# A change to a kernel

A Trainium2 kernel in raw Bass. Each change is traced through the code before it is run; then its result is given, and at the end why.

## The inputs

From the reference program:

~~~python
kernel_name = 'mk_gnn_preln_d2_gnn_r8_310ea3'
~~~

The reference program's inputs, by name, type and shape:

~~~text
x: float32 [6250, 64]
src: int32 [206250]
dst: int32 [206250]
L0_gnn_W1: float32 [64, 128]
L0_gnn_b1: float32 [128]
L0_gnn_W2: float32 [128, 128]
L0_gnn_b2: float32 [128]
L0_gnn_W3: float32 [128, 128]
L0_gnn_b3: float32 [128]
L0_gnn_W4: float32 [128, 64]
L0_gnn_b4: float32 [64]
L1_gnn_WM1: float32 [64, 128]
L1_gnn_bM1: float32 [128]
L1_gnn_WM2: float32 [128, 128]
L1_gnn_bM2: float32 [128]
L1_gnn_WM3: float32 [128, 64]
L1_gnn_bM3: float32 [64]
L1_gnn_WU1: float32 [128, 128]
L1_gnn_bU1: float32 [128]
L1_gnn_WU2: float32 [128, 128]
L1_gnn_bU2: float32 [128]
L1_gnn_WU3: float32 [128, 64]
L1_gnn_bU3: float32 [64]
~~~

## The kernel

This version passes the check below. Parts that the changes do not touch are left out, as marked.

~~~python
import numpy as np
import concourse.bass as bass
from concourse import mybir
from contextlib import ExitStack
FP32 = mybir.dt.float32
BF16 = mybir.dt.bfloat16
I32 = mybir.dt.int32
ALU = mybir.AluOpType
ACT = mybir.ActivationFunctionType
AX = mybir.AxisListType
P = 128
N = 6250
E = 206250
F = 64
H = 128
NW = -(-N // P)
NWP = -(-NW // 4) * 4
NB4 = NWP // 4
NT = -(-E // (P * P))
NCH = -(-E // P)
J = 38
COLS = NT * P + 40
XM = J - 1
# ... lines 24 to 30 stand in the diff
RB = 8192
FAR = 64 * P
SKIP = NT * P
KEPT = 64
assert J * P < RB and NW <= 64
class Phase:
    def __init__(self, nc, tag):
        self.nc, self.tag, self.ctx, self.sems = nc, tag, ExitStack(), []
    def sb(self, name, shape, dt=FP32):
        return self.ctx.enter_context(self.nc.sbuf_tensor(f"{self.tag}_{name}", shape, dt))
    def ps(self, name, shape, dt=FP32):
        return self.ctx.enter_context(self.nc.psum_tensor(f"{self.tag}_{name}", shape, dt))
    def sem(self, name):
        self.sems.append(self.ctx.enter_context(self.nc.semaphore(f"{self.tag}_{name}")))
        return self.sems[-1]
# ... lines 46 to 55 left out
def group_pairs(eng, row):
    return eng.value_load(row[0:1, 2 * NW:2 * NW + 1], min_val=NW // 2 - 2, max_val=GMAX // 2 - 2) + 2
def sort_edges(nc, tag, src, dst, dram, row, left):
    with ExitStack() as ctx:
        def sb(name, shape, dt):
            return ctx.enter_context(nc.sbuf_tensor(name, shape, dt))
        key = sb("key", [P, COLS], FP32)
# ... lines 63 to 65 left out
        tri = sb("tri", [P, P], BF16)
        ones = sb("ones", [P, P], BF16)
# ... lines 68 to 71 left out
        minus64w = sb("minus64w", [P, NW], FP32)
        with Phase(nc, "columns") as ph:
            tmp = ph.sb
            srow = tmp("srow", [P, NT, P], I32)
            drow = tmp("drow", [P, NT, P], I32)
            bits = tmp("bits", [P, NT, P], I32)
            hi = tmp("hi", [P, NT, P], I32)
            rows = [tmp(n, [P, NT, P], FP32) for n in ("key_row", "tile_row", "slow_row", "dlow_row")]
            dhi = tmp("dhi", [P, NT, P], FP32)
            dmax = tmp("dmax", [P, NT], FP32)
            dmin = tmp("dmin", [P, NT], FP32)
            cid1 = tmp("cid1", [P, NT], FP32)
            wgrid = tmp("wgrid", [P, NW, NT], FP32)
            hit = tmp("hit", [P, 2, NW, NT], FP32)
# ... lines 86 to 88 left out
            steps = tmp("steps", [NW, NCH // J + 1], FP32)
# ... lines 90 to 99 left out
            step = ph.sem("vector_steps")
# ... lines 101 to 111 left out
            with nc.Block() as block:
# ... lines 113 to 134 left out
                def _(pool):
                    nc.gpsimd.memset(drow[:, NT - 1, :], FAR).then_inc(padded, 1)
                    nc.gpsimd.memset(srow[:, NT - 1, :], 0).then_inc(padded, 1)
# ... lines 138 to 141 left out
                    nc.gpsimd.iota(minus64w[:, :], [[-64, NW]], 0, 0, **kw).then_inc(consts, 1)
                    nc.gpsimd.iota(cid1[:, :], [[P, NT]], 1, 1, **kw).then_inc(consts, 1)
                    nc.gpsimd.iota(wgrid[:, :, :], [[1, NW], [0, NT]], 0, 0, **kw).then_inc(consts, 1)
                    nc.gpsimd.iota(steps[:, :], [[J, NCH // J + 1]], 0, 0, **kw).then_inc(consts, 1)
# ... lines 146 to 149 left out
                    nc.gpsimd.memset(low[:, :, NT * P:COLS], 0.0).then_inc(consts, 1)
                @block.vector
                def _(dve):
                    done = [0]
                    def link(ins):
                        done[0] += 1
                        ins.then_inc(step, 1)
                        dve.wait_ge(step, done[0])
# ... lines 158 to 171 left out
                    link(v.tensor_scalar(hi[:, :, :], drow[:, :, :], 127, None, ALU.bitwise_and))
                    link(v.tensor_scalar(dlow_row[:, :, :], hi[:, :, :], 1.0, None, ALU.add))
                    rows_done = done[0]
                    assert rows_done == ROWS_DONE
                    v.tensor_reduce(dmax[:, :], dhi[:, :, :], AX.X, ALU.max)
                    link(v.tensor_reduce(dmin[:, :], dhi[:, :, :], AX.X, ALU.min))
                    wide = [P, NW, NT]
                    v.tensor_tensor(hit[:, 0, :, :], dmax[:, None, :].broadcast_to(wide), wgrid[:, :, :], ALU.is_ge)
                    link(v.tensor_tensor(hit[:, 1, :, :], dmin[:, None, :].broadcast_to(wide), wgrid[:, :, :], ALU.is_le))
                    link(v.tensor_scalar(dmax[:, :], cid1[:, :], float(-1 - NT * P), None, ALU.add))
                    v.tensor_tensor(hit[:, 0, :, :], hit[:, 0, :, :], dmax[:, None, :].broadcast_to(wide), ALU.mult)
                    link(v.tensor_tensor(hit[:, 1, :, :], hit[:, 1, :, :], cid1[:, None, :].broadcast_to(wide), ALU.mult))
                    v.tensor_reduce(ends[:, 0, :], hit[:, 0, :, :], AX.X, ALU.min)
                    link(v.tensor_reduce(ends[:, 1, :], hit[:, 1, :, :], AX.X, ALU.max))
                    assert done[0] == ENDS_DONE
                    for t in range(NT):
# ... lines 188 to 190 left out
                        v.tensor_copy(key[:, c], b[:, 0, :])
# ... lines 192 to 196 left out
                    link(v.tensor_scalar(span[:, 0:1], span[:, 0:1], float(NT * P), None, ALU.add))
                    link(v.tensor_tensor(span[:, 2:3], span[:, 1:2], span[:, 0:1], ALU.subtract))
                    link(v.tensor_scalar(stepped[:, :], steps[:, :], span[:, 2:3], None, ALU.is_lt))
                    link(v.tensor_reduce(span[:, 3:4], stepped[:, :], AX.X, ALU.add))
# ... lines 201 to 205 left out
                    link(v.tensor_scalar(pairs_i[:, 0:1], pe_tot[0:1, :], -3.0, None, ALU.add))
                    link(v.tensor_scalar(pairs_i[:, 1:2], pairs_i[:, 0:1], 1, None, ALU.logical_shift_right))
                    link(v.tensor_copy(pairs_f[:, 0:1], pairs_i[:, 1:2]))
                    v.tensor_copy(row[:, 2 * NW:2 * NW + 1], pairs_f[:, 0:1])
                    v.tensor_scalar(row[:, 2 * NW + 1:2 * NW + 2], pairs_f[:, 0:1], float(KEPT // 2 - 2), None, ALU.min)
                    v.tensor_scalar(row[:, 2 * NW + 2:2 * NW + 3], pairs_f[:, 0:1], 2.0, 4.0, ALU.mult, ALU.add).then_inc(table_done, 1)
                @block.tensor
                def _(pe):
                    pe.wait_ge(step, ROWS_DONE)
                    for t in range(NT):
                        if t >= 4:
                            pe.wait_ge(copied, t - 3)
                        for k in range(4):
                            last = nc.tensor.transpose(pt[t % 4][:, k, :], rows[k][:, t, :], ident[:, :])
                        last.then_inc(turned, 1)
                    pe.wait_ge(step, ENDS_DONE)
# ... lines 222 to 224 left out
                    nc.tensor.matmul(pe_tot[:, :], onesf[:, :], span[:, 3:4], start=True, stop=True).then_inc(summed, 1)
        ph = ctx.enter_context(Phase(nc, "sort"))
        sb, MAIN = ph.sb, 4 * MAIN_BLOCKS
        def pair(name, shape, dt):
            return [ph.sb(f"{name}{i}", shape, dt) for i in range(2)]
        grid_k = sb("grid_k", [P, P, J], BF16)
        grid_a = sb("grid_a", [P, NW, J], BF16)
        grid_x = sb("grid_x", [P, 3, J], FP32)
        grid_r = sb("grid_r", [P, SLOTS - MAIN], FP32)
        stage_key = sb("stage_key", [P, 2, J], BF16)
# ... lines 235 to 241 stand in the diff
        low_main = pair("low_main", [P, 2, J], BF16)
        low_f = sb("low_f", [P, 2, J])
        resets = sb("resets", [P, NW, J])
        ranks = sb("ranks", [P, NW, J])
        picked = sb("picked", [P, NW, J])
        rank = sb("rank", [P, J])
        fields = sb("fields", [P, 5, J], I32)
        row_of = pair("row_of", [P, J], BF16)
        is_main = sb("is_main", [P, J], BF16)
        is_extra = sb("is_extra", [P, J], BF16)
        xslot = pair("xslot", [P, J], FP32)
        nx_i = sb("nx_i", [P, 2, NW], I32)
        nx = sb("nx", [P, 3, NW])
        nx_end = pair("nx_end", [P, NW], FP32)
        nb_i = sb("nb_i", [P, 2], I32)
        nb_max = sb("nb_max", [P, 1])
        left_f = sb("left_f", [1, 2])
        ones_f = sb("ones_f", [P, NW])
        tile_rb = sb("tile_rb", [P, NW])
# ... lines 261 to 263 left out
        meta = pair("meta", [P, 4], I32)
        sorted_sb = pair("sorted_sb", [P, 2, SLOTS], BF16)
        ps_base = [ph.ps(f"ps_base{i}", [P, NW]) for i in range(2)]
        ps_cnt = [ph.ps(f"ps_cnt{i}", [P, NW]) for i in range(2)]
        ps_rank = ph.ps("ps_rank", [P, 7, J])
        ps_sorted = [ph.ps(f"ps_sorted{i}", [P, 2, SLOTS]) for i in range(2)]
        assert NW % 7 == 0
        sem = ph.sem
        grids = sem("grids_ready")
# ... lines 273 to 282 stand in the diff
        nb_ready = sem("nb_ready")
        picked_ready = sem("picked_ready")
        summed = sem("ranks_summed")
        rare_scalars = sem("rare_scalars")
        extra_ready = sem("extra_ready")
        main_ready = sem("main_ready")
        placed = sem("placed")
        meta_ready = sem("meta_ready")
        cargoed = sem("cargoed")
        permuted = sem("permuted")
        sorted_out = sem("sorted_copied")
        stored = [sem(f"stored{i}") for i in range(2)]
        rare_stored = [sem(f"rare_stored{i}") for i in range(2)]
        meta_stored = [sem(f"meta_stored{i}") for i in range(2)]
        passed = sem("passed")
        def over_groups(eng, body):
            n = group_pairs(eng, row)
            for b in range(2):
                body(b, b, True)
            with eng.Fori(1, n) as i:
                for b in range(2):
                    body(i * 2 + b, b, False)
# ... lines 305 to 349 stand in the diff
                nc.gpsimd.iota(grid_k[:, :, :], [[1, P], [0, J]], 0, 0, **kw)
                nc.gpsimd.iota(grid_x[:, :, :], [[1, 3], [0, J]], 1, 0, **kw)
                nc.gpsimd.iota(grid_r[:, :], [[1, SLOTS - MAIN]], MAIN - NW + 1, 0, **kw).then_inc(grids, 1)
                for b in range(2):
                    nc.gpsimd.memset(cargo[b][:, :, MAIN:SLOTS, :], 0.0).then_inc(zeroed, 1)
                dirty = [pool.alloc_register(f"pool_dirty{b}") for b in range(2)]
                for b in range(2):
                    pool.reg_mov(dirty[b], 0)
                copies = pool.alloc_register("pool_rare_groups")
                pool.reg_mov(copies, 1)
                def cargo_of(g, b, first):
                    pool.wait_ge(nb_ready, g + 1)
                    pool.sem_inc(passed, 1)
                    nb = pool.value_load(meta[b][0:1, 1:2], min_val=0, max_val=SLOTS // 4)
                    pool.wait_ge(extra_ready, g + 1)
                    pool.wait_ge(permuted, g + 1)
                    pool.sem_inc(passed, 1)
                    with pool.If(pool.snap(dirty[b], min_val=0, max_val=1) > 0):
                        nc.gpsimd.memset(cargo[b][:, :, MAIN:SLOTS, :], 0.0).then_inc(zeroed, 1)
                        pool.reg_mov(dirty[b], 0)
                    with pool.If(nb > MAIN_BLOCKS):
                        done = pool.snap(copies, min_val=1, max_val=1 << 20)
                        nc.gpsimd.tensor_copy(low_f[:, :, :], stage_low[:, b, :, :]).then_inc(rare_scalars, 1)
                        pool.wait_ge(rare_scalars, done)
                        pool.sem_inc(passed, 1)
                        for k in range(2):
                            for j in range(J):
                                nc.gpsimd.tensor_scalar(cargo[b][:, k, MAIN:SLOTS, j], grid_r[:, :], xslot[b][:, j:j + 1],
                                                        low_f[:, k, j:j + 1], ALU.is_equal, ALU.mult)
                        pool.reg_mov(dirty[b], 1)
                        pool.reg_add(copies, copies, 1)
                    for k in range(2):
                        last = nc.gpsimd.tensor_tensor(cargo[b][:, k, NW:MAIN, :], extra[b][:, :, :],
# ... lines 383 to 390 stand in the diff
            @block.vector
# ... lines 392 to 397 stand in the diff
                v.memset(ones_f[:, :], 1.0)
                dve.wait_ge(grids, 1)
                v.tensor_scalar(lane_x[:, 1:2], lane_x[:, 0:1], 0.0, None, ALU.is_ge).then_inc(lanes, 1)
                v.tensor_scalar(lane_x[:, 2:3], lane_x[:, 0:1], 0.0, None, ALU.is_lt).then_inc(lanes, 1)
# ... lines 402 to 413 stand in the diff
                                    row_of[b][:, None, :].broadcast_to([P, P, J]), ALU.is_equal).then_inc(placed, 1)
                def copy_out(g, b):
                    dve.wait_ge(permuted, g + 3)
                    dve.wait_ge(stored[b], (g - b) * 8 + 16)
                    dve.wait_ge(rare_stored[b], (g - b) * 8 + 16)
                    v.tensor_copy(sorted_sb[b][:, :, :], ps_sorted[b][:, :, :]).then_inc(sorted_out, 1)
                def ended_before(g, b):
                    v.tensor_scalar(ended[:, :], nx_end[b][:, 0:NW - 1], lane_x[:, 0:1], None, ALU.is_le).then_inc(meta_steps, 1)
                def count_ended(g, b):
                    dve.wait_ge(meta_steps, g * 2 + 1)
                    v.tensor_reduce(ended_n[:, :], ended[:, :], AX.X, ALU.add).then_inc(meta_steps, 1)
# ... lines 425 to 512 stand in the diff
                dve.wait_ge(lanes, 4)
# ... lines 514 to 564 stand in the diff
                n = over_groups(sp, store)
                for b in range(2):
                    sp.wait_ge(stored[b], n * 16 + 16)
                    sp.wait_ge(rare_stored[b], n * 16 + 16)
                    sp.wait_ge(meta_stored[b], n * 16)
                sp.sem_inc(passed, 1)
def known_pairs(eng, row):
    return eng.value_load(row[0:1, 2 * NW + 1:2 * NW + 2], min_val=NW // 2 - 2, max_val=KEPT // 2 - 2) + 2
def over_pairs(eng, row, body):
    n = known_pairs(eng, row)
    for b in range(2):
        body(b, b)
    with eng.Fori(1, n) as i:
        for b in range(2):
            body(i * 2 + b, b)
    return n
def aggregate(nc, tag, dram, row, parts, width, acc, build):
    with Phase(nc, tag) as ph:
        B = MAIN_BLOCKS
# ... lines 584 to 587 left out
        assert (B - 1) % RING == 0
# ... lines 589 to 613 left out
        def at_start(g, upto):
            return isinstance(g, int) and g < upto
# ... lines 616 to 625 left out
        with nc.Block() as block:
            @block.sync
            def _(sp):
                def load(g, b):
                    if not at_start(g, 2):
                        sp.wait_ge(added, g - 1)
                    sp.dma_start(metas[b][:, :, :].rearrange("o p k -> o (p k)"),
                                 dram["meta"][bass.ds(g, 1), :, :].rearrange("o p k -> o (p k)")).then_inc(meta_in[b], 16)
                    if build:
                        sp.dma_start(lists[b][:, :, :].rearrange("p k s -> p (k s)"),
                                     dram["main"][bass.ds(g, 1), :, :].rearrange("o p k -> (o p) k")).then_inc(list_in[b], 16)
# ... lines 637 to 652 left out
            def _(pool):
# ... lines 654 to 656 left out
                def fetch_tiles(g, b):
                    pool.wait_ge(meta_in[b], (g - b) * 8 + 16)
                    pool.sem_inc(meta_seen, 1)
# ... lines 660 to 662 left out
                    for x in range(3):
                        last = nc.gpsimd.tensor_copy(
                            xtiles[b][:, x, :].bitcast(I32),
                            parts[:, bass.ds(a[x], 1), :, :].rearrange("p o t f -> p (o t f)").bitcast(I32))
                    last.then_inc(tiles_ready, 1)
                over_pairs(pool, row, fetch_tiles)
            @block.vector
            def _(dve):
                v = nc.vector
                wreg = dve.alloc_register(f"{tag}_window")
                def load_window(g, b):
                    dve.wait_ge(meta_in[b], (g - b) * 8 + 16)
                    dve.sem_inc(meta_seen, 1)
                    dve.reg_mov(wreg, dve.value_load(metas[b][0:1, 0, 2:3], min_val=0, max_val=NW - 1))
                def add_group(g, b):
                    w = dve.snap(wreg, min_val=0, max_val=NW - 1)
                    dve.wait_ge(group_out, g + 1)
                    v.tensor_reduce(total[b][:, :], ps_out[b][:, :, :].rearrange("p t f -> p f t"), AX.X,
                                    ALU.add).then_inc(totalled, 1)
                    dve.wait_ge(totalled, g + 1)
                    to = acc[:, bass.ds(w, 1), :].rearrange("p o f -> p (o f)")
                    v.tensor_tensor(to, to, total[b][:, :], ALU.add).then_inc(added, 1)
# ... lines 685 to 706 left out
            def _(pe):
                def use(g, b, k):
# ... lines 709 to 716 left out
                    for c in range(4):
                        last = nc.tensor.matmul(ps_out[b][:, :, :], cnts[b][:, k, c, :], tile(b, 4 * k + c),
                                                start=(k == 0 and c == 0), stop=(k == B - 1 and c == 3))
                    if k == B - 1:
                        last.then_inc(group_out, 1)
                    elif not build and k % PIECE == PIECE - 1:
                        last.then_inc(piece_used, 1)
                def count_and_use(g, b):
                    for k in range(B):
# ... lines 726 to 728 left out
                        for c in range(4):
                            last = nc.tensor.matmul(ps_cnts[slot(k)][:, c, :], hot[slot(k)][:, 0, :, c],
                                                    hot[slot(k)][:, 1, :, c], start=True, stop=True)
                        last.then_inc(cnt_ready, 1)
# ... lines 733 to 745 left out
            if build:
                @block.scalar
                def _(act):
                    def copy_counts(g, b):
# ... lines 750 to 752 left out
                        for k in range(B):
                            act.wait_ge(cnt_ready, g * B + k + 1)
                            nc.scalar.activation(cnts[b][:, k, :, :], ps_cnts[slot(k)][:, :, :],
                                                 ACT.Identity).then_inc(cnt_copied, 1)
# ... lines 757 to 762 left out
                    act.sem_inc(meta_seen, 1)
def aggregate_rest(nc, tag, dram, row, left, parts, width, acc):
    with Phase(nc, tag) as ph:
        meta = ph.sb("meta", [1, P, 4], I32)
# ... lines 767 to 785 left out
        seen = {e: ph.sem(f"{e}_seen") for e in ("sp", "dve", "act", "pe")}
        def over_rest(eng, name, of_group, of_block):
            def registers(what):
# ... lines 789 to 793 left out
            def groups(lo, hi, first_block):
                with eng.Fori(lo, hi) as g:
                    if name == "sp":
                        for s in seen.values():
                            eng.wait_ge(s, g + 1)
                        eng.dma_start(meta[:, :, :].rearrange("o p k -> o (p k)"),
                                      dram["meta"][bass.ds(g, 1), :, :].rearrange("o p k -> o (p k)")).then_inc(meta_in, 16)
                    eng.wait_ge(meta_in, g * 16 + 16)
                    eng.sem_inc(passed, 1)
# ... lines 803 to 809 left out
                    eng.sem_inc(seen[name], 1)
# ... lines 811 to 816 left out
        with nc.Block() as block:
            @block.gpsimd
            def _(pool):
                nc.gpsimd.iota(grid4[:, :, :], [[1, P], [0, 4]], 1, 0,
                               allow_small_or_imprecise_dtypes=True).then_inc(grid_ready, 1)
                for s in seen.values():
                    pool.sem_inc(s, 1)
                pool.sem_inc(added, 1)
            @block.sync
            def _(sp):
                def load_columns(g, number, m):
                    sp.wait_ge(added, m)
                    sp.dma_start(cols[:, :, 0:4 * MAIN_BLOCKS],
                                 dram["main"][bass.ds(g, 1), :, :].rearrange("o p (k s) -> (o p) k s", k=2)).then_inc(main_in, 16)
                    sp.wait_ge(main_in, number * 16)
                    sp.sem_inc(passed, 1)
                    rare = sp.value_load(meta[0:1, 0, 1:2], min_val=0, max_val=SLOTS // 4)
                    with sp.If(rare > MAIN_BLOCKS):
                        sp.dma_start(cols[:, :, 4 * MAIN_BLOCKS:SLOTS],
                                     dram["rare"][bass.ds(g, 1), :, :].rearrange("o p (k s) -> (o p) k s", k=2)).then_inc(rare_in, 16)
                        sp.reg_add(rare_r, rare_r, 16)
                        sp.wait_ge(rare_in, sp.snap(rare_r, min_val=16, max_val=1 << 24))
                        sp.sem_inc(passed, 1)
                    sp.sem_inc(cols_ready, 1)
# ... lines 841 to 844 left out
            def _(dve):
# ... lines 846 to 849 left out
                def start(g, number, m):
                    dve.reg_mov(wreg, dve.value_load(meta[0:1, 0, 2:3], min_val=0, max_val=NW - 1))
                    dve.wait_ge(cols_ready, number)
                    dve.sem_inc(passed, 1)
                def add_block(t, m):
# ... lines 855 to 859 left out
                    v.tensor_reduce(total[:, :], ps_out[:, :, :].rearrange("p t f -> p f t"), AX.X,
                                    ALU.add).then_inc(totalled, 1)
                    dve.wait_ge(totalled, m)
                    to = acc[:, bass.ds(w, 1), :].rearrange("p o f -> p (o f)")
                    v.tensor_tensor(to, to, total[:, :], ALU.add).then_inc(added, 1)
                    dve.wait_ge(added, m + 1)
                    dve.sem_inc(passed, 1)
                over_rest(dve, "dve", start, add_block)
            @block.scalar
            def _(act):
                def copy_counts(t, m):
                    act.wait_ge(cnt_ready, m)
                    nc.scalar.activation(cnts[:, :, :], ps_cnts[:, :, :], ACT.Identity).then_inc(cnt_copied, 1)
                over_rest(act, "act", lambda g, number, m: None, copy_counts)
            @block.tensor
            def _(pe):
                def use(t, m):
                    pe.wait_ge(hot_ready, m)
                    for c in range(4):
                        last = nc.tensor.matmul(ps_cnts[:, c, :], hot[:, 0, :, c], hot[:, 1, :, c], start=True, stop=True)
                    last.then_inc(cnt_ready, 1)
                    tiles = []
                    for c in range(4):
                        a = pe.value_load(meta[0:1, bass.ds(t * 4 + c, 1), 0:1].rearrange("o s k -> o (s k)"),
                                          min_val=0, max_val=NW - 1)
                        tiles.append(parts[:, bass.ds(a, 1), :, :].rearrange("p o t f -> p (o t) f"))
                    pe.wait_ge(cnt_copied, m)
                    for c in range(4):
                        last = nc.tensor.matmul(ps_out[:, :, :], cnts[:, c, :], tiles[c], start=(c == 0), stop=(c == 3))
                    last.then_inc(block_out, 1)
                over_rest(pe, "pe", lambda g, number, m: None, use)
def normalize(nc, tag, x, out, scratch):
    with Phase(nc, tag) as ph:
        stats = ph.sb("stats", [P, 4, NWP])
        eps = ph.sb(f"eps", [P, 1])
        step = ph.sem(f"normalize_steps")
        rooted = ph.sem(f"rooted")
        with nc.Block() as block:
            @block.vector
            def _(dve):
                v = nc.vector
                done = [0]
                def link(ins):
                    done[0] += 1
                    ins.then_inc(step, 1)
                    dve.wait_ge(step, done[0])
# ... lines 906 to 916 left out
            def _(act):
                act.wait_ge(step, 5)
                nc.scalar.activation(stats[:, 3, :], stats[:, 2, :], ACT.Sqrt, bias=eps[:, 0:1], scale=1.0 / F).then_inc(rooted, 1)
def split_parts(nc, tag, x, parts, scratch):
    with Phase(nc, tag) as ph:
        half = [ph.sem(f"split{i}") for i in range(4)]
        with nc.Block() as block:
# ... lines 924 to 929 left out
            def _(dve):
                v = nc.vector
                dve.wait_ge(half[0], 1)
                v.tensor_tensor(scratch, x, parts[:, :, 0, :], ALU.subtract).then_inc(half[1], 1)
                dve.wait_ge(half[2], 1)
                dve.wait_ge(half[1], 1)
                v.tensor_tensor(parts[:, :, 2, :], scratch, parts[:, :, 1, :], ALU.subtract).then_inc(half[3], 1)
                dve.wait_ge(half[3], 1)
def perceptron(nc, tag, ident, x, hidden, last, width, finish):
    with Phase(nc, tag) as ph:
# ... lines 940 to 964 left out
        with nc.Block() as block:
            @block.tensor
            def _(pe):
                def turn(n, b):
                    pe.wait_ge(fetched, n + 1)
                    pe.sem_inc(seen, 1)
# ... lines 971 to 991 left out
            def _(pool):
                pool.sem_inc(copied, 2)
                def fetch(n, b):
                    pool.wait_ge(copied, n + 1)
                    nc.gpsimd.tensor_copy(xs[b][:, :, :], x[:, bass.ds(n * 4, 4), :]).then_inc(fetched, 1)
                over_batches(pool, [fetch])
            @block.scalar
            def _(act):
                def relu(m):
                    def run(n, b):
                        act.wait_ge(product[m], n + 1)
                        nc.scalar.activation(hid[b][m][:, :], ps_h[b][:, :], ACT.Relu, bias=hidden[m][1]).then_inc(relued[m], 1)
# ... lines 1004 to 1006 left out
            def _(dve):
                dve.sem_inc(finished, 2)
# ... lines 1009 to 1019 left out
def gnn(nc, a, out):
    with ExitStack() as ctx:
        def sb(name, shape, dt=FP32):
            return ctx.enter_context(nc.sbuf_tensor(name, shape, dt))
        MAIN = 4 * MAIN_BLOCKS
        dram = {
            "main": nc.dram_tensor("main_columns", [GMAX, P, 2 * MAIN], BF16).ap(),
            "rare": nc.dram_tensor("rare_columns", [GMAX, P, 2 * (SLOTS - MAIN)], BF16).ap(),
            "meta": nc.dram_tensor("group_tables", [GMAX, P, 4], I32).ap(),
            "window": nc.dram_tensor("window_table", [2 * NW], I32).ap(),
            "counts": nc.dram_tensor("edge_counts", [KEPT, P, MAIN * P], BF16).ap(),
        }
        row = sb("row", [1, 2 * NW + 3], I32)
# ... lines 1033 to 1036 left out
        weight, bias = {}, {}
# ... lines 1038 to 1049 left out
        with nc.sbuf_tensor("ramp", [P, P], FP32) as ramp, nc.sbuf_tensor("lane", [P, 1], FP32) as lane, nc.Block() as block:
            @block.sync
            def _(sp):
                loads = 0
                for name in _INS[3:]:
# ... lines 1055 to 1060 left out
                    else:
                        sp.dma_start(bias[name][:, :], a[name].rearrange("(f o) -> f o", o=1)).then_inc(loaded, 16)
# ... lines 1063 to 1085 left out
        def biased(name, out_of, width, relu=False):
            def finish(dve, n, ps, sem):
                v = nc.vector
                to = out_of[:, bass.ds(n * 4, 4), :]
                ins = v.tensor_tensor(to, ps[:, :, :], Bc[name][:, None, :].broadcast_to([P, 4, width]), ALU.add)
                if not relu:
                    return ins
                ins.then_inc(sem, 1)
# ... lines 1094 to 1125 left out
def residual(nc, bias, x, to, scratch):
    def finish(dve, n, ps, sem):
        v = nc.vector
        mid = scratch[:, bass.ds(n * 4, 4), :]
        v.tensor_tensor(mid, ps[:, :, :], bias[:, None, :].broadcast_to([P, 4, F]), ALU.add).then_inc(sem, 1)
# ... lines 1131 to 1151 left out
~~~

## The check

Each version is built for the chip and then run in the instruction-level simulator with its race detector on. The run must end, and the outputs must be finite and agree with the reference within bounds. A version can fail by a data race, a semaphore race, a deadlock, NaN or inf, wrong values, a read of memory that it has not written, or a refusal by the build. The simulator fills memory that was never written with NaN and refuses most reads of bytes that still belong to an earlier tile.

## Change 1, to the kernel above

~~~diff
--- before.py
+++ after.py
@@ -24,7 +24,8 @@
 SLOTS = -(-(NW + XM) // 4) * 4
 XS = SLOTS - NW
 MAIN_BLOCKS = -(-(NW + 3) // 4)
-GROUP_STEPS = 18
+COUNT_STEPS = 7
+RANK_STEPS = 8
 ROWS_DONE = 10
 ENDS_DONE = 15
 GMAX = NW * -(-NCH // J) + 3
@@ -235,7 +236,8 @@
         stage_tile = sb("stage_tile", [P, 2, J], BF16)
         stage_low = sb("stage_low", [P, 2, 2, J], BF16)
         stage_win = sb("stage_win", [P, 2, 1], FP32)
-        bucket = pair("bucket", [P, NW, J], BF16)
+        bucket = sb("bucket", [P, 2, NW, J], BF16)
+        bucket_kept = sb("bucket_kept", [P, 2, NW, J], BF16)
         place = pair("place", [P, P, J], BF16)
         cargo = pair("cargo", [P, 2, SLOTS, J], BF16)
         extra = pair("extra", [P, 3, J], BF16)
@@ -273,10 +275,15 @@
         lanes = sem("lanes_ready")
         zeroed = sem("rare_columns_zeroed")
         staged = sem("staged")
+        key_staged = sem("key_staged")
+        key_free = sem("key_free")
+        bucket_copied = sem("bucket_copied")
         stage_free_pool = sem("stage_free_pool")
         stage_free_dve = sem("stage_free_dve")
         bucketed = sem("bucketed")
         based = sem("based")
+        count_steps = sem("count_steps")
+        scanned = sem("scanned")
         steps = sem("rank_steps")
         meta_steps = sem("meta_steps")
         resets_set = sem("resets_set")
@@ -305,45 +312,65 @@
             return n
         def over_groups_peeled(eng, body):
             n = group_pairs(eng, row)
-            body(0, 0, True, True, False)
-            body(1, 1, False, True, False)
+            body(0, 0, 0, 2)
+            body(1, 1, 1, 2)
             with eng.Fori(1, n - 1) as i:
-                body(i * 2, 0, False, False, False)
-                body(i * 2 + 1, 1, False, False, False)
-            body(n * 2 - 2, 0, False, False, False)
-            body(n * 2 - 1, 1, False, False, True)
+                body(i * 2, 0, 2, 2)
+                body(i * 2 + 1, 1, 2, 2)
+            body(n * 2 - 2, 0, 2, 1)
+            body(n * 2 - 1, 1, 2, 0)
             return n
         with nc.Block() as block:
             @block.scalar
             def _(act):
-                def stage(b, col, w):
+                registers = {n: act.alloc_register(f"act_{n}") for n in ("number", "column", "column_before", "window_before")}
+                def value(name, least, most):
+                    return act.snap(registers[name], min_val=least, max_val=most)
+                def stage_key_of(col, w):
+                    m = value("number", 1, GMAX)
+                    act.wait_ge(key_free, m)
+                    nc.scalar.activation(stage_key[:, bass.ds((m + 1) & 1, 1), :].rearrange("p o j -> p (o j)"),
+                                         key[:, bass.ds(col, J)], ACT.Identity,
+                                         bias=minus64w[:, bass.ds(w, 1)]).then_inc(key_staged, 1)
+                def stage_rest(m, col, w):
+                    b = (m + 1) & 1
                     def of(t):
                         return t[:, bass.ds(b, 1), :].rearrange("p o j -> p (o j)")
-                    nc.scalar.activation(of(stage_key), key[:, bass.ds(col, J)], ACT.Identity, bias=minus64w[:, bass.ds(w, 1)])
+                    act.wait_ge(stage_free_pool, m)
+                    act.wait_ge(stage_free_dve, m)
                     nc.scalar.activation(of(stage_tile), tile_of[:, bass.ds(col, J)], ACT.Identity)
                     nc.scalar.activation(of(stage_win), window_no[:, bass.ds(w, 1)], ACT.Identity)
                     nc.scalar.activation(stage_low[:, bass.ds(b, 1), :, :].rearrange("p o k j -> p (o k) j"), low[:, :, bass.ds(col, J)],
                                          ACT.Identity).then_inc(staged, 1)
-                g_r = act.alloc_register("act_group")
-                col_r = act.alloc_register("act_column")
-                def stage_next(col, w):
-                    g = act.snap(g_r, min_val=0, max_val=GMAX)
-                    act.wait_ge(stage_free_pool, g + 1)
-                    act.wait_ge(stage_free_dve, g + 1)
-                    stage(g & 1, col, w)
-                act.reg_mov(g_r, 0)
+                    act.wait_ge(bucketed, m)
+                    act.wait_ge(cargoed, m)
+                    nc.scalar.activation(bucket_kept[:, bass.ds(b, 1), :, :].rearrange("p o a j -> p (o a j)"),
+                                         bucket[:, bass.ds(b, 1), :, :].rearrange("p o a j -> p (o a j)"),
+                                         ACT.Identity).then_inc(bucket_copied, 1)
+                def stage_before():
+                    stage_rest(value("number", 2, GMAX) - 1, value("column_before", 0, SKIP), value("window_before", 0, NW - 1))
+                act.reg_mov(registers["number"], 1)
+                act.reg_mov(registers["column_before"], 0)
+                act.reg_mov(registers["window_before"], 0)
                 with act.Fori(0, NW) as w:
-                    act.reg_mov(col_r, act.value_load(row[0:1, bass.ds(w * 2, 1)], min_val=0, max_val=NT * P))
+                    act.reg_mov(registers["column"], act.value_load(row[0:1, bass.ds(w * 2, 1)], min_val=0, max_val=NT * P))
                     n = act.value_load(row[0:1, bass.ds(w * 2 + 1, 1)], min_val=1, max_val=NCH // J + 1)
                     with act.Fori(0, n):
-                        stage_next(act.snap(col_r, min_val=0, max_val=SKIP), w)
-                        act.reg_add(g_r, g_r, 1)
-                        act.reg_add(col_r, col_r, J)
-                stage_next(SKIP, NW - 1)
+                        stage_key_of(value("column", 0, SKIP), w)
+                        with act.If(value("number", 1, GMAX) > 1):
+                            stage_before()
+                        act.reg_mov(registers["column_before"], registers["column"])
+                        act.reg_mov(registers["window_before"], w)
+                        act.reg_add(registers["column"], registers["column"], J)
+                        act.reg_add(registers["number"], registers["number"], 1)
+                stage_key_of(SKIP, NW - 1)
+                stage_before()
+                stage_rest(value("number", 1, GMAX), SKIP, NW - 1)
             @block.gpsimd
             def _(pool):
                 kw = dict(allow_small_or_imprecise_dtypes=True)
                 pool.sem_inc(stage_free_pool, 2)
+                pool.sem_inc(cargoed, 2)
                 nc.gpsimd.iota(grid_a[:, :, :], [[1, NW], [0, J]], 0, 0, **kw)
                 nc.gpsimd.iota(tile_rb[:, :], [[RB, NW]], 0, 0, **kw)
                 nc.gpsimd.iota(lane_x[:, 0:1], [[0, 1]], -NW, 1, **kw)
@@ -383,8 +410,9 @@
                                                        stage_low[:, b, k, None, :].broadcast_to([P, 3, J]), ALU.mult)
                     last.then_inc(stage_free_pool, 1)
                     pool.wait_ge(main_ready, g + 1)
+                    pool.wait_ge(bucket_copied, g + 1)
                     for k in range(2):
-                        last = nc.gpsimd.tensor_tensor(cargo[b][:, k, 0:NW, :], bucket[b][:, :, :],
+                        last = nc.gpsimd.tensor_tensor(cargo[b][:, k, 0:NW, :], bucket_kept[:, b, :, :],
                                                        low_main[b][:, k, None, :].broadcast_to([P, NW, J]), ALU.mult)
                     last.then_inc(cargoed, 1)
                 over_groups(pool, cargo_of)
@@ -392,6 +420,7 @@
             def _(dve):
                 v = nc.vector
                 dve.sem_inc(stage_free_dve, 2)
+                dve.sem_inc(key_free, 2)
                 dve.sem_inc(sorted_out, 2)
                 v.memset(resets[:, :, :], 0.0)
                 v.memset(nb_max[:, :], 0.0)
@@ -402,12 +431,15 @@
                 dve.wait_ge(lanes, 2)
                 v.tensor_tensor(lane_x[:, 2:3], lane_x[:, 2:3], part[:, :], ALU.mult).then_inc(lanes, 1)
                 dve.wait_ge(lanes, 3)
-                def to_bucket(g, b, first):
-                    dve.wait_ge(staged, g + 1)
-                    if not first:
-                        dve.wait_ge(cargoed, g - 1)
-                    v.tensor_tensor(bucket[b][:, :, :], grid_a[:, :, :],
+                def to_bucket(g, b):
+                    dve.wait_ge(key_staged, g + 1)
+                    if not (isinstance(g, int) and g < 2):
+                        dve.wait_ge(bucket_copied, g - 1)
+                        dve.wait_ge(picked_ready, g - 1)
+                    v.tensor_tensor(bucket[:, b, :, :], grid_a[:, :, :],
                                     stage_key[:, b, None, :].broadcast_to([P, NW, J]), ALU.is_equal).then_inc(bucketed, 1)
+                    dve.wait_ge(bucketed, g + 1)
+                    dve.sem_inc(key_free, 1)
                 def place_rows(g, b):
                     dve.wait_ge(permuted, g + 1)
                     v.tensor_tensor(place[b][:, :, :], grid_k[:, :, :],
@@ -425,88 +457,104 @@
                 def column_tile(g, b):
                     dve.wait_ge(meta_steps, g * 2 + 2)
                     v.tensor_scalar(meta[b][:, 0:1], ended_n[:, :], lane_x[:, 1:2], lane_x[:, 2:3], ALU.mult, ALU.add).then_inc(meta_ready, 1)
-                def group(g, b, head, first, last):
+                def table_of(g, b):
+                    def window():
+                        dve.wait_ge(staged, g + 1)
+                        v.tensor_copy(meta[b][:, 2:4], stage_win[:, b, :].broadcast_to([P, 2]))
+                    return [window, lambda: ended_before(g, b), lambda: count_ended(g, b), lambda: column_tile(g, b)]
+                def counts(g, b, first, between):
+                    done = [0]
+                    between = list(between)
+                    def step(ins):
+                        ins.then_inc(count_steps, 1)
+                        done[0] += 1
+                        if between:
+                            between.pop(0)()
+                        dve.wait_ge(count_steps, g * COUNT_STEPS + done[0])
+                    dve.wait_ge(based, g + 1)
+                    step(v.tensor_scalar(nx_i[:, 0, :], ps_cnt[b][:, :], 128.0, -1.0, ALU.max, ALU.add))
+                    step(v.tensor_scalar(nx_i[:, 1, :], nx_i[:, 0, :], 7, None, ALU.logical_shift_right))
+                    step(v.tensor_copy(nx[:, 0, :], nx_i[:, 1, :]))
+                    step(v.tensor_tensor_scan(nx_end[b][:, :], ones_f[:, :], nx[:, 0, :], 0.0, ALU.mult, ALU.add))
+                    v.tensor_copy(nb_i[:, 0:1], nx_end[b][:, NW - 1:NW])
+                    step(v.tensor_tensor(nx[:, 1, :], nx_end[b][:, :], nx[:, 0, :], ALU.subtract))
+                    v.tensor_scalar(nb_i[:, 1:2], nb_i[:, 0:1], 2, None, ALU.logical_shift_right)
+                    step(v.scalar_tensor_tensor(nx[:, 2, :], nx[:, 1, :], float(RB), tile_rb[:, :], ALU.mult, ALU.add))
+                    if not first:
+                        dve.wait_ge(meta_stored[b], (g - b) * 8)
+                    v.tensor_scalar(meta[b][:, 1:2], nb_i[:, 1:2], float(MAIN_BLOCKS), None, ALU.add).then_inc(nb_ready, 1)
+                    v.tensor_tensor(resets[:, :, 0], nx[:, 2, :], ps_base[b][:, :], ALU.add).then_inc(resets_set, 1)
+                    dve.wait_ge(nb_ready, g + 1)
+                    step(v.tensor_tensor(nb_max[:, :], nb_max[:, :], meta[b][:, 1:2], ALU.max))
+                    for f in between:
+                        f()
+                    assert done[0] == COUNT_STEPS
+                def scan(g, b):
+                    dve.wait_ge(resets_set, g + 1)
+                    v.tensor_tensor_scan(ranks[:, :, :].rearrange("p a j -> p (a j)"),
+                                         resets[:, :, :].rearrange("p a j -> p (a j)"),
+                                         bucket[:, b, :, :].rearrange("p a j -> p (a j)"),
+                                         0.0, ALU.max, ALU.add).then_inc(scanned, 1)
+                    dve.wait_ge(scanned, g + 1)
+                    v.tensor_tensor(picked[:, :, :], ranks[:, :, :], bucket[:, b, :, :], ALU.mult).then_inc(picked_ready, 1)
+                def rows_and_slots(g, b):
                     done = [0]
                     def step(ins):
                         ins.then_inc(steps, 1)
                         done[0] += 1
                         return done[0]
                     def after(number):
-                        dve.wait_ge(steps, g * GROUP_STEPS + number)
-                    before = (lambda f, *a: None) if head else (lambda f, *a: f(g - 1, 1 - b, *a))
-                    dve.wait_ge(based, g + 1)
-                    a = step(v.tensor_scalar(nx_i[:, 0, :], ps_cnt[b][:, :], 128.0, -1.0, ALU.max, ALU.add))
-                    before(ended_before)
-                    after(a)
-                    a = step(v.tensor_scalar(nx_i[:, 1, :], nx_i[:, 0, :], 7, None, ALU.logical_shift_right))
-                    before(count_ended)
-                    after(a)
-                    a = step(v.tensor_copy(nx[:, 0, :], nx_i[:, 1, :]))
-                    before(column_tile)
-                    after(a)
-                    a = step(v.tensor_tensor_scan(nx_end[b][:, :], ones_f[:, :], nx[:, 0, :], 0.0, ALU.mult, ALU.add))
-                    if not first:
-                        copy_out(g - 2, b)
-                    after(a)
-                    a = step(v.tensor_tensor(nx[:, 1, :], nx_end[b][:, :], nx[:, 0, :], ALU.subtract))
-                    v.tensor_copy(nb_i[:, 0:1], nx_end[b][:, NW - 1:NW])
-                    after(a)
-                    a = step(v.scalar_tensor_tensor(nx[:, 2, :], nx[:, 1, :], float(RB), tile_rb[:, :], ALU.mult, ALU.add))
-                    after(a)
-                    c = step(v.tensor_scalar(nb_i[:, 1:2], nb_i[:, 0:1], 2, None, ALU.logical_shift_right))
-                    v.tensor_tensor(resets[:, :, 0], nx[:, 2, :], ps_base[b][:, :], ALU.add).then_inc(resets_set, 1)
-                    after(c)
-                    if not first:
-                        dve.wait_ge(meta_stored[b], (g - b) * 8)
-                    v.tensor_scalar(meta[b][:, 1:2], nb_i[:, 1:2], float(MAIN_BLOCKS), None, ALU.add).then_inc(nb_ready, 1)
-                    dve.wait_ge(resets_set, g + 1)
-                    a = step(v.tensor_tensor_scan(ranks[:, :, :].rearrange("p a j -> p (a j)"),
-                                                  resets[:, :, :].rearrange("p a j -> p (a j)"),
-                                                  bucket[b][:, :, :].rearrange("p a j -> p (a j)"),
-                                                  0.0, ALU.max, ALU.add))
-                    dve.wait_ge(nb_ready, g + 1)
-                    v.tensor_tensor(nb_max[:, :], nb_max[:, :], meta[b][:, 1:2], ALU.max)
-                    after(a)
-                    v.tensor_tensor(picked[:, :, :], ranks[:, :, :], bucket[b][:, :, :], ALU.mult).then_inc(picked_ready, 1)
-                    before(place_rows)
-                    v.tensor_copy(meta[b][:, 2:3], stage_win[:, b, :])
-                    v.tensor_copy(meta[b][:, 3:4], stage_win[:, b, :])
+                        dve.wait_ge(steps, g * RANK_STEPS + number)
                     dve.wait_ge(summed, g + 1)
                     a = step(v.tensor_reduce(rank[:, :], ps_rank[:, :, :].rearrange("p a j -> p j a"), AX.X, ALU.add))
                     after(a)
                     a = step(v.tensor_scalar(fields[:, 0, :], rank[:, :], -1.0, None, ALU.add))
-                    if not last:
-                        to_bucket(g + 1, 1 - b, head)
                     after(a)
-                    r = step(v.tensor_scalar(fields[:, 1, :], fields[:, 0, :], 127, None, ALU.bitwise_and))
+                    v.tensor_scalar(fields[:, 1, :], fields[:, 0, :], 127, None, ALU.bitwise_and)
                     q = step(v.tensor_scalar(fields[:, 4, :], fields[:, 0, :], RB - 1, None, ALU.bitwise_and))
-                    f = step(v.tensor_scalar(fields[:, 2, :], fields[:, 0, :], 13, None, ALU.arith_shift_right))
+                    v.tensor_scalar(fields[:, 2, :], fields[:, 0, :], 13, None, ALU.arith_shift_right)
                     after(q)
                     q = step(v.tensor_scalar(fields[:, 3, :], fields[:, 4, :], 7, None, ALU.arith_shift_right))
                     v.tensor_copy(row_of[b][:, :], fields[:, 1, :])
                     after(q)
                     m = step(v.tensor_scalar(is_main[:, :], fields[:, 3, :], 0.0, None, ALU.is_equal))
                     x = step(v.tensor_tensor(xslot[b][:, :], fields[:, 2, :], fields[:, 3, :], ALU.add))
+                    dve.wait_ge(staged, g + 1)
                     after(m)
                     v.tensor_tensor(low_main[b][:, :, :], stage_low[:, b, :, :],
                                     is_main[:, None, :].broadcast_to([P, 2, J]), ALU.mult).then_inc(main_ready, 1)
                     e = step(v.scalar_tensor_tensor(is_extra[:, :], rank[:, :], 0.0, is_main[:, :], ALU.is_gt, ALU.is_gt))
                     after(x)
                     v.tensor_tensor(xslot[b][:, :], xslot[b][:, :], stage_tile[:, b, :], ALU.subtract).then_inc(stage_free_dve, 1)
+                    after(e)
                     dve.wait_ge(stage_free_dve, g + 3)
                     x = step(v.tensor_tensor(xslot[b][:, :], xslot[b][:, :], is_extra[:, :], ALU.mult))
                     after(x)
                     v.tensor_tensor(extra[b][:, :, :], grid_x[:, :, :],
                                     xslot[b][:, None, :].broadcast_to([P, 3, J]), ALU.is_equal).then_inc(extra_ready, 1)
                     dve.sem_inc(passed, 1)
-                    assert done[0] == GROUP_STEPS
-                to_bucket(0, 0, True)
+                    assert done[0] == RANK_STEPS
+                def group(g, b, before, behind):
+                    scan(g, b)
+                    if before:
+                        place_rows(g - 1, 1 - b)
+                    others = table_of(g, b)
+                    if before == 2:
+                        others.append(lambda: copy_out(g - 2, b))
+                    if behind:
+                        counts(g + 1, 1 - b, before == 0, others)
+                    else:
+                        for f in others:
+                            f()
+                    if behind == 2:
+                        to_bucket(g + 2, b)
+                    rows_and_slots(g, b)
+                for b in range(2):
+                    to_bucket(b, b)
+                counts(0, 0, True, [])
                 n = over_groups_peeled(dve, group)
                 place_rows(n * 2 - 1, 1)
-                ended_before(n * 2 - 1, 1)
                 copy_out(n * 2 - 2, 0)
-                count_ended(n * 2 - 1, 1)
-                column_tile(n * 2 - 1, 1)
                 copy_out(n * 2 - 1, 1)
                 v.tensor_scalar(left_f[:, 0:1], nb_max[0:1, :], float(MAIN_BLOCKS), None, ALU.is_gt)
                 v.tensor_scalar(left_f[:, 1:2], row[0:1, 2 * NW + 2:2 * NW + 3], float(KEPT), None, ALU.is_gt).then_inc(lanes, 1)
@@ -514,51 +562,52 @@
                 v.tensor_tensor(left[:, :], left_f[:, 0:1], left_f[:, 1:2], ALU.max)
             @block.tensor
             def _(pe):
-                def base(g, b, first):
+                def base(g, b):
                     pe.wait_ge(bucketed, g + 1)
-                    if not first:
+                    if not (isinstance(g, int) and g < 2):
                         pe.wait_ge(resets_set, g - 1)
                     for j in range(J):
-                        nc.tensor.matmul(ps_base[b][:, :], tri[:, :], bucket[b][:, :, j],
+                        nc.tensor.matmul(ps_base[b][:, :], tri[:, :], bucket[:, b, :, j],
                                          start=(j == 0), stop=(j == J - 1))
                     for j in range(J):
-                        last = nc.tensor.matmul(ps_cnt[b][:, :], ones[:, :], bucket[b][:, :, j],
+                        last = nc.tensor.matmul(ps_cnt[b][:, :], ones[:, :], bucket[:, b, :, j],
                                                 start=(j == 0), stop=(j == J - 1))
                     last.then_inc(based, 1)
                 def permute(g, b):
                     pe.wait_ge(placed, g + 1)
-                    pe.wait_ge(cargoed, g + 1)
+                    pe.wait_ge(cargoed, g + 3)
                     pe.wait_ge(stage_free_pool, g + 3)
                     pe.wait_ge(sorted_out, g + 1)
                     for j in range(J):
                         last = nc.tensor.matmul(ps_sorted[b][:, :, :], place[b][:, :, j], cargo[b][:, :, :, j],
                                                 start=(j == 0), stop=(j == J - 1))
                     last.then_inc(permuted, 1)
-                def group(g, b, head, first, last):
+                def group(g, b, before, behind):
                     pe.wait_ge(picked_ready, g + 1)
                     for i in range(NW // 7):
                         end = nc.tensor.matmul(ps_rank[:, :, :], ident[:, :], picked[:, 7 * i:7 * i + 7, :],
                                                start=(i == 0), stop=(i == NW // 7 - 1))
                     end.then_inc(summed, 1)
-                    if not last:
-                        base(g + 1, 1 - b, head)
-                    if not head:
+                    if before:
                         permute(g - 1, 1 - b)
+                    if behind == 2:
+                        base(g + 2, b)
                 pe.sem_inc(permuted, 2)
-                base(0, 0, True)
+                for b in range(2):
+                    base(b, b)
                 n = over_groups_peeled(pe, group)
                 permute(n * 2 - 1, 1)
             @block.sync
             def _(sp):
                 def store(g, b, first):
+                    sp.wait_ge(meta_ready, g + 1)
+                    sp.dma_start(dram["meta"][bass.ds(g, 1), :, :].rearrange("o p k -> (o p) k"),
+                                 meta[b][:, :]).then_inc(meta_stored[b], 16)
                     sp.wait_ge(sorted_out, g + 3)
                     sp.dma_start(dram["main"][bass.ds(g, 1), :, :].rearrange("o p (k s) -> (o p) k s", k=2),
                                  sorted_sb[b][:, :, 0:MAIN]).then_inc(stored[b], 16)
                     sp.dma_start(dram["rare"][bass.ds(g, 1), :, :].rearrange("o p (k s) -> (o p) k s", k=2),
                                  sorted_sb[b][:, :, MAIN:SLOTS]).then_inc(rare_stored[b], 16)
-                    sp.wait_ge(meta_ready, g + 1)
-                    sp.dma_start(dram["meta"][bass.ds(g, 1), :, :].rearrange("o p k -> (o p) k"),
-                                 meta[b][:, :]).then_inc(meta_stored[b], 16)
                 for b in range(2):
                     sp.sem_inc(stored[b], 16)
                     sp.sem_inc(rare_stored[b], 16)
~~~

### Trace

1. Diff, in order.
 - Constants: GROUP_STEPS is replaced by COUNT_STEPS=7 and RANK_STEPS=8.
 - Buffers: `bucket` becomes one tensor [P,2,NW,J]; `bucket_kept` is new, 2·49·38·2 = 7448 bytes per partition.
 - Semaphores: key_staged, key_free, bucket_copied, count_steps, scanned.
 - over_groups_peeled passes (before, behind).
 - Scalar stages keys one group ahead and copies bucket to bucket_kept.
 - Pool adds 2 to cargoed and reads bucket_kept.
 - Vector splits a group into counts, scan, table_of and rows_and_slots; counts(g+1) runs inside group(g).
 - PE: base runs two ahead; permute waits cargoed g+3.
 - Sync: the meta store moves ahead of the `sorted_out` wait.

2. Step counts. `counts` issues max, shift, copy, scan, subtract, scalar_tensor_tensor and nb_max: 7. `rows_and_slots` issues rank, fields 0, 4 and 3, is_main, xslot, is_extra and xslot mult: 8. Both asserts hold. Producers without an increment (nb_i, fields 1 and 2, row_of) are each followed by a counted instruction on the in-order Vector queue, and its wait stands before the use.

3. Bucket lifetime. Could to_bucket(g+2) overwrite a bucket still being read? It waits `bucket_copied, g+1` (the Scalar copy) and `picked_ready, g+1` (scan and product). The PE read by base(g) finished before counts(g) passed `based, g+1`. bucket_kept: Scalar waits `cargoed, m`; with 2 preset, m=3 needs cargo(0), the earlier reader of that slot. Both close.

4. First trips, deadlock. Scalar: key(1); key(2), rest(1); key(3), rest(2).
 - Vector: to_bucket(0) and (1) need keys 1 and 2. group(0): counts(1) needs based 2; window needs staged 1; to_bucket(2) needs key 3 (key_free 3, from to_bucket(0)) and bucket_copied 1.
 - PE: base(0), base(1), rank(0), base(2). group(1) does permute(0) once cargoed reaches 3, then base(3).
 - group(2) of Vector runs copy_out(0) on permuted 3, and counts(3) on based 4.
 No cycle appears.

5. The meta wait in `counts`. For g+2, inside group(g+1), Vector waits for the store of group g. Sync issues that store after store(g-1), which needs sorted_out g+2, from copy_out(g-1). That copy is the fifth item of `between`, popped at step 5; the meta wait stands after step 6. It is therefore already issued: no hang.

6. Last trip. Pairs are ((T-3)>>1)+2, where T is the number of real groups. T=49 gives 25 pairs, 50 groups; Scalar stages T+1=50. T=50 gives 25 pairs too, but Scalar would run rest(51), which waits `bucketed` 51 while only 50 come. Does T come out even? One step per window gives T=49; 43 steps in each of 49 windows gives 2107. Both are odd. Real spans depend on inputs not printed, so the hang is possible but not shown.

7. Other reuse at distance two. low_main, extra and xslot of slot b: rows_and_slots(g+2) follows copy_out(g) in group(g+2), which waits permuted g+3, and permute(g) waited for cargoed g+3, that is cargo(g). place: permuted g+1 covers permute(g-2). picked and ps_rank: `summed` and `picked_ready`. ps_base and ps_cnt: resets_set g+1 before base(g+2). stage_low and stage_win: stage_free_dve is incremented after the window copy and low_main on the same queue; stage_free_pool follows Pool's extra product. All close.

8. The moved store and the other reader of meta. Pool reads `nb = pool.value_load(meta[b][0:1, 1:2], ...)` in cargo(g), after `nb_ready, g+1`. Vector writes the same bytes in counts(g+2): `v.tensor_scalar(meta[b][:, 1:2], ...)`, now in group(g+1). What orders Pool's read before that write?
 - Before the change, the store of group g stood behind `sorted_out, g+3`, so behind permute(g), so behind cargo(g) and its load. Then meta_stored carried the order.
 - Now the store of g needs only `meta_ready, g+1` and, by Sync's order, sorted_out g+2. That comes from copy_out(g-1), permute(g-1), cargoed g+2: cargo(g-1) only.

9. The other waits Vector has passed by then, with g=2 and the write in counts(4), in group(3).
 - based 5: base(4) follows permute(1), so cargo(1).
 - staged 4: rest(4) waits stage_free_pool 4 and cargoed 4, both cargo(1).
 - bucket_copied 3: rest(3), cargoed 3, cargo(0).
 - place_rows(2): permuted 3, cargo(0). copy_out(1): permuted 4, cargo(1).
 - summed 3 and key_staged 5: nothing later from Pool.
 Cargo(2)'s load of meta[0] comes after cargo(1) on Pool and has released nothing Vector waited on. `passed` is waited on in no printed line here. The read and the overwrite are unordered. As the Trainium skill's architecture page states, engines run in parallel and only semaphores order them.

10. Would the read be early in practice? Pool reaches the load just after cargo(1) is issued, well before counts(4), so the value is probably right; the order still does not exist. The kernel elsewhere guards overwrites of buffers read by value_load: aggregate_rest waits on every `seen` semaphore before reloading its meta, so such reads do matter for ordering.

11. Space. 7448 bytes are added; the total cannot be formed from the printed lines. The new Scalar copies are SBUF to SBUF with bf16, which is legal.

12. Weighing. The meta word is left without an order between Pool's load of group g and Vector's write of group g+2, on every run from the first reuse of a slot. The even-T hang depends on data and would come only at the end. The forecast is a data race on `meta[b][:, 1:2]`.

Verdict before the run: it fails with a data race (chance of passing: 27 in 100).

### Result

The version failed with a data race.

~~~text
RaceCondition: Single-core race (core 0)
WRITE(sort_meta0) without proper synchronization with prior op READ(sort_meta0) which is Pool_sequencer instruction #72, but this WRITE is only synchronized with Pool_sequencer instructions through #62.
Prior Instruction I-629 :  PL TensorLoad out=[R[Pool_tmp_load_sort_meta0_628]] in=[dt.int32@sort_meta0_set+1:[[4, 1], [1, 1]]] 
Current Instruction I-1244 : DVE TensorScalarPtr wait:S[sort_meta_stored0]>=16 out=[dt.int32@sort_meta0_set+1:[[4, 128], [1, 1]]] in=[dt.int32@sort_nb_i_set+1:[[2, 128], [1, 1]], 13] op0=AluOpType.add reverse0=False op1=AluOpType.bypass reverse1=False apply_transpose=False is_tensor_scalar_addr=False is_scalar_tensor_tensor=False is_tensor_tensor_scan=False negate_second_output=False  update:S[sort_nb_ready]++1
~~~

## Trying a fix

Step 8 already found this fault, and step 9 ruled out the other orders. Pool's TensorLoad I-629 is the `value_load` of sort_meta0; DVE's I-1244 is the overwrite in counts(2), waiting only sort_meta_stored0 >= 16. Pool must signal its load, and Vector must await that signal.

~~~diff
--- before.py
+++ after.py
@@ -289,4 +289,5 @@
         resets_set = sem("resets_set")
         nb_ready = sem("nb_ready")
+        nb_read = sem("nb_read")
         picked_ready = sem("picked_ready")
         summed = sem("ranks_summed")
@@ -389,4 +390,5 @@
                     pool.sem_inc(passed, 1)
                     nb = pool.value_load(meta[b][0:1, 1:2], min_val=0, max_val=SLOTS // 4)
+                    pool.sem_inc(nb_read, 1)
                     pool.wait_ge(extra_ready, g + 1)
                     pool.wait_ge(permuted, g + 1)
@@ -483,4 +485,5 @@
                     if not first:
                         dve.wait_ge(meta_stored[b], (g - b) * 8)
+                        dve.wait_ge(nb_read, g - 1)
                     v.tensor_scalar(meta[b][:, 1:2], nb_i[:, 1:2], float(MAIN_BLOCKS), None, ALU.add).then_inc(nb_ready, 1)
                     v.tensor_tensor(resets[:, :, 0], nx[:, 2, :], ps_base[b][:, :], ALU.add).then_inc(resets_set, 1)
~~~

Load(g-2) raises `nb_read` to g-1, exactly what counts(g) awaits, so the reuse is ordered. All increments come from Pool's sequencer in order. Pool reaches that load after cargo(g-3), whose inputs are ready before counts(g), so no cycle forms. One more semaphore is used. The remaining risks are the even-T hang of step 6, which this patch leaves alone, and a later race that the first stop hid. Passing is likelier than not. Chance of passing: 77 in 100.

The patched version passed the check.

The pass confirms that Pool's load is now ordered before Vector's overwrite; the patched version was not run on a chip. The patch cures the fault, giving up only Vector's freedom to overwrite before that load. Two-ahead staging and the earlier meta store stay. "waiting only sort_meta_stored0 >= 16" fits the instruction's own wait: Vector had also passed others, such as `based` 3. No other printed place reads the reused word by register load.

## Why change 1 failed

The Trainium skill's architecture page says that engines run in parallel and only semaphores order them. Before the change several waits protected the pair: the meta store stood behind `sorted_out`, and ahead of the meta write of group g Vector itself had passed `cargoed, g - 1` in to_bucket(g) and, in copy_out(g-2), a permute that follows cargo(g-2). Now the meta write of counts(g) runs in group(g-1), after copy_out(g-3), and to_bucket(g) waits for `bucket_copied` instead, so these waits reach no later than cargo(g-3).

On a chip a late Pool could load group 2's count and take the wrong rare branch; not run.

The trace in hindsight. The forecast before the run was right. Step 8 decided it: it asked what orders Pool's load before the new write. Step 8 credits the old order to the moved store only; Vector's own waits in copy_out and to_bucket also gave it.

Step 9, false: under "staged 4" it lists "stage_free_pool 4 and cargoed 4". The `cargoed` wait stands after the `staged` increment, so staged 4 carries stage_free_pool 4 and, through rest(3), cargoed 3. The finding is unaffected.

Step 9 worked g=2 against counts(4); the message shows the pair already at counts(2).

Step 6's T rests on left-out lines and inputs. Its hang code is unchanged in the patched version, which ran to the end, so those inputs do not trigger it; other inputs are not run. Step 10's "probably right" is a guess.

To carry over. When a write to a reused slot moves earlier, or a wait that stood before it or before a store it relies on is moved or replaced, list every reader of that slot, register loads by another engine included, and find what still orders each before the write.
